# A change to a kernel

A Trainium2 kernel in raw Bass. Each change is traced through the code before it is run; then its result is given, and at the end why.

## The inputs

From the reference program:

~~~python
kernel_name = 'mk_gnn_resnorm_d2_gnn_r8_998bb6'
~~~

The reference program's inputs, by name, type and shape:

~~~text
x: float32 [6250, 256]
src: int32 [106250]
dst: int32 [106250]
L0_gnn_gamma: float32 [256]
L0_gnn_beta: float32 [256]
L0_gnn_W_l: float32 [256, 256]
L0_gnn_b_l: float32 [256]
L0_gnn_W_r: float32 [256, 256]
L1_gnn_W1l: float32 [256, 256]
L1_gnn_b1l: float32 [256]
L1_gnn_W1r: float32 [256, 256]
L1_gnn_W2l: float32 [256, 256]
L1_gnn_b2l: float32 [256]
L1_gnn_W2r: float32 [256, 256]
L1_gnn_W3l: float32 [256, 256]
L1_gnn_b3l: float32 [256]
L1_gnn_W3r: float32 [256, 256]
~~~

## The kernel

This version passes the check below. Parts that the changes do not touch are left out, as marked.

~~~python
from contextlib import ExitStack
import concourse.bass as bass
from concourse import mybir
P = 128
NODES = 6250
D = 256
EDGES = 106250
NT = -(-NODES // P)
NPAD = NT * P
ET = -(-EDGES // P)
EPAD = ET * P
KH = D // P
LAYERS = 4
# ... lines 14 to 21 left out
GP = 112
GC = NG // GP
# ... lines 24 to 27 left out
CHUNK_WIDTH = [P] + [P // 2] * (CH - 1)
CHUNK_BASE = [0] + [min(max(j * P * NODES // EDGES - P // 4, 0), P // 2) for j in range(1, CH)]
KW = GD * NT
PT = 7
# ... lines 32 to 38 left out
AX_X = mybir.AxisListType.X
F16 = mybir.dt.float16
F32 = mybir.dt.float32
I32 = mybir.dt.int32
U32 = mybir.dt.uint32
class Mem:
    def __init__(self, nc, ctx):
        self.nc, self.ctx = nc, ctx
    def sb(self, name, shape, dt=F32):
        return self.ctx.enter_context(self.nc.sbuf_tensor(name, shape, dt))
    def ps(self, name, shape, dt=F32):
        return self.ctx.enter_context(self.nc.psum_tensor(name, shape, dt))
    def sem(self, name):
        return self.ctx.enter_context(self.nc.semaphore(name))
class Shared:
    def __init__(self, mem):
        self.ident = mem.sb("ident", [P, P])
        self.ident16 = mem.sb("ident16", [P, P], F16)
        self.ones = mem.sb("ones", [P, P])
        self.eps = mem.sb("eps", [P, 1])
        self.iota = mem.sb("iota", [P, KW], F16)
        self.vec = mem.sb("vec", [P, 6, D])
        self.key_t = mem.sb("key_t", [P, GW * GP], F16)
        self.lo_t = mem.sb("lo_t", [P, GW * GP], F16)
        self.chunk_src = mem.sb("chunk_src", [P, CC * GP], I32)
# ... lines 64 to 70 stand in the diff
    plan_t = mem.sb("w_plan", [GP, 4, CC])
    first_dst = mem.sb("w_first_dst", [GP, GC])
    row_f = mem.sb("w_row_f", [GP, GC + CC])
    row_i = mem.sb("w_row_i", [GP, GC + CC], I32)
# ... lines 75 to 87 left out
    lo = mem.sb("w_lo", [GP, GC, P])
# ... lines 89 to 91 left out
    ps_t = [mem.ps(f"w_ps{i}", [P, 512]) for i in range(8)]
    made = mem.sem("w_made")
    heads_in = mem.sem("w_heads_in")
    params_in = mem.sem("w_params_in")
# ... lines 96 to 106 left out
    turned = mem.sem("w_turned")
    total_ready = mem.sem("w_total_ready")
# ... lines 109 to 114 stand in the diff
             for i in range(0, n, PER)]
    assert len(BANKS) <= 8
    def wide(columns, n=GC):
        return columns.unsqueeze(2).to_broadcast([GP, n, P])
    with nc.Block() as block:
        @block.sync
        def _(sp):
# ... lines 122 to 130 stand in the diff
                           allow_small_or_imprecise_dtypes=True).then_inc(made, 1)
            nc.gpsimd.memset(sh.ident[:], 0.0).then_inc(made, 1)
            nc.gpsimd.iota(sh.iota[:], pattern=[[1, KW]], base=0, channel_multiplier=0,
                           allow_small_or_imprecise_dtypes=True).then_inc(made, 1)
            nc.gpsimd.memset(sh.ones[:], 1.0).then_inc(made, 1)
            nc.gpsimd.memset(sh.eps[:], EPS).then_inc(made, 1)
# ... lines 137 to 159 left out
        def _(act):
            for c in range(GC + CC):
# ... lines 162 to 174 stand in the diff
                    last = nc.tensor.transpose(ps_t[b][:, c * GP:(c + 1) * GP], source[:, i + c, :],
                                               sh.ident[0:GP, 0:GP])
                last.then_inc(turned, 1)
            pe.wait_ge(total_ready, 1)
            pe.wait_ge(copied, 1)
            nc.tensor.matmul(ps_t[0][0:1, 0:2], sh.ones[0:GP, 0:1], total[:], start=True, stop=True).then_inc(total_done, 1)
        @block.vector
        def _(dve):
            steps = [0]
            def link(ins):
# ... lines 185 to 190 stand in the diff
            for c in range(GC + CC):
                first = first_dst[:, c:c + 1] if c < GC else plan_t[:, 0, c - GC:c - GC + 1]
# ... lines 193 to 195 left out
                                        ALU.is_lt).then_inc(compared, 1)
            dve.wait_ge(ranked, GC + CC)
# ... lines 198 to 203 stand in the diff
            link(nc.vector.scalar_tensor_tensor(out=start_f[:], in0=row_f[:, 0:GC], scalar=float(P), in1=in_row[:],
# ... lines 205 to 210 stand in the diff
            nc.vector.tensor_tensor(chunk_dst[:], pairs[:, :, :, 1], wide(plan_t[:, 2, :], CC),
                                    ALU.subtract).then_inc(chunks_ready, 1)
# ... lines 213 to 219 left out
            link(nc.vector.tensor_scalar(low_bits[:], pairs[:, :, :, 0], P - 1, None, ALU.bitwise_and))
            nc.vector.tensor_copy(lo[:], low_bits[:]).then_inc(lo_ready, 1)
            nc.vector.tensor_scalar(bits[:], pairs[:, :, :, 0], 7, None, ALU.logical_shift_right).then_inc(v, 1)
            steps[0] += 1
# ... lines 224 to 229 stand in the diff
            whole, rest = DT * P // GD // GP, DT * P // GD % GP
            flat = sh.deg[:].rearrange("p c j -> p (c j)")
            link(nc.vector.tensor_reduce(strips_deg[:, 0:1], flat[:, 0:GD * whole], AX_X, ALU.add))
            link(nc.vector.memset(strips_deg[:, 1:2], 0.0))
            link(nc.vector.tensor_reduce(strips_deg[0:rest, 1:2], flat[0:rest, GD * whole:GD * (whole + 1)], AX_X,
                                         ALU.add))
            link(nc.vector.tensor_tensor(total[:, 1:2], total[:, 1:2], strips_deg[:, 0:1], ALU.add))
            link(nc.vector.tensor_tensor(total[:, 1:2], total[:, 1:2], strips_deg[:, 1:2], ALU.add))
            nc.vector.tensor_reduce(total[:, 0:1], flat, AX_X, ALU.add).then_inc(total_ready, 1)
# ... lines 239 to 246 stand in the diff
    agg_dram = nc.dram_tensor("g_agg", (NPAD, D + 1), F32, kind="Internal").ap()
    earlier = mem.sb("g_earlier", [P, P])
    zero = mem.sb("g_zero", [P, D + 1])
    pair = mem.sb("g_pair", [P, 2], I32)
# ... lines 251 to 254 left out
    before = mem.sb("g_before", [P, P])
# ... lines 256 to 267 left out
    stats = mem.sb("g_stats", [P, 6])
    mv = mem.sb("g_mv", [P, 2])
# ... lines 270 to 294 left out
    NODE_STEPS = [11, 4, 4, 11]
# ... lines 296 to 301 left out
    def gpsimd(pool):
# ... lines 303 to 310 left out
        for layer in range(LAYERS):
# ... lines 312 to 314 left out
            with pool.Fori(0, ET) as t:
# ... lines 316 to 322 left out
                pool.indirect_dma_start(
                    out=old[:], out_offset=None, in_=agg_dram,
                    in_offset=bass.IndirectOffsetOnAxis(ap=pair[:, 1:2].bitcast(U32), axis=0),
                    bounds_check=NPAD - 1, oob_is_err=False).then_inc(old_in, 16)
# ... lines 327 to 329 left out
                pool.indirect_dma_start(
                    out=agg_dram, out_offset=bass.IndirectOffsetOnAxis(ap=put_idx[:].bitcast(U32), axis=0),
                    in_=new[:], in_offset=None,
                    bounds_check=NPAD - 1, oob_is_err=False).then_inc(put_out, 16)
# ... lines 334 to 339 stand in the diff
            sp.dma_start(rows(h_dram[0], i), y[:]).then_inc(node_out, 16)
# ... lines 341 to 343 left out
        sp.dma_start(rows(h_dram[0], NT - 1), y[:]).then_inc(node_out, 16)
# ... lines 345 to 374 left out
    def vector(dve):
        def norm(source, at, roots):
            nc.vector.bn_stats(stats[:], source).then_inc(v, 1)
            dve.wait_ge(v, at + 1)
            nc.vector.memset(spare[:], 0.0)
            nc.vector.bn_aggr(mv[:], stats[:]).then_inc(v, 1)
            dve.wait_ge(v, at + 2)
            nc.vector.tensor_scalar_add(col[:, 0:1], mv[:, 1:2], EPS).then_inc(v, 1)
            dve.wait_ge(root, roots)
            nc.vector.reciprocal(col[:, 2:3], col[:, 1:2]).then_inc(v, 1)
            dve.wait_ge(v, at + 4)
            return nc.vector.tensor_scalar(z[:] if source is not y[:] else y[:], source, mv[:, 0:1],
# ... lines 387 to 392 stand in the diff
            norm(h_t[:], at, i + 1).then_inc(v, 1)
            dve.wait_ge(v, at + 5)
            nc.vector.tensor_tensor(z[:], z[:], vec[:, 4, :], ALU.mult).then_inc(v, 1)
            dve.wait_ge(v, at + 6)
            nc.vector.tensor_tensor(z[:], z[:], vec[:, 5, :], ALU.add).then_inc(v, 1)
# ... lines 398 to 400 left out
        for layer in range(LAYERS):
# ... lines 402 to 423 left out
            with dve.Fori(0, NT) as i:
                steps = NODE_STEPS[layer]
# ... lines 426 to 439 left out
                else:
# ... lines 441 to 451 left out
                    nc.vector.reciprocal(col[:, 2:3], col[:, 1:2]).then_inc(v, 1)
                    dve.wait_ge(v, at + 9)
                    nc.vector.tensor_scalar(y[:], z[:], mv[:, 0:1], col[:, 2:3], ALU.subtract,
                                            ALU.mult).then_inc(v, 1)
# ... lines 456 to 458 left out
            if layer == 0:
# ... lines 460 to 466 stand in the diff
                at = t * EDGE_STEPS + v_at_edges(layer)
                pe.wait_ge(v, at + 2)
                nc.tensor.transpose(ps_dst[:], dst_wide[:], ident[:]).then_inc(turned_dst, 1)
# ... lines 470 to 472 left out
            with pe.Fori(0, NT) as i:
                pe.wait_ge(v, i * NODE_STEPS[layer] + v_at_nodes(layer) + 3)
                for k in range(KH):
                    nc.tensor.transpose(ps_turn[:, 0, k, :], mean_t[:, k * P:(k + 1) * P], ident[:])
                    last = nc.tensor.transpose(ps_turn[:, 1, k, :], h_t[:, k * P:(k + 1) * P], ident[:])
                last.then_inc(turn_done, 1)
                pe.wait_ge(ready, 1 + i * 2 + 2 * NT * layer + 1)
                for side in range(2):
                    for k in range(KH):
                        last = nc.tensor.matmul(ps_out[:], turned[:, side, k, :], w[:, layer, side, k, :],
# ... lines 483 to 485 left out
class Strip:
    def __init__(self, layer, half, odd):
        self.layer, self.half, self.odd = layer, half, odd
        self.s = 2 * half + odd
        self.q = layer * NS + self.s
        self.slot = (layer * NS + odd) % 2
        self.index = 0 if self.is_strip(0) else 3 * self.s - 1
    def is_strip(self, s):
        return isinstance(self.s, int) and self.s == s
# ... lines 495 to 515 left out
    strip = Strip(0, (tile - DT + 1) // 2, (tile - DT + 1) % 2) if tile >= DT else Strip(0, tile // 4, tile // 2 % 2)
# ... lines 517 to 519 left out
def for_strips(eng, layer, body):
    body(Strip(layer, 0, 0))
    body(Strip(layer, 0, 1))
    with eng.Fori(0, (NS - 3) // 2) as k:
# ... lines 524 to 533 stand in the diff
    return range(SG * h // NT, SG * (h + 1) // NT)
TURN_AT, ROOT_AT, PROJECT_AT, Y_AT, SQRT_AT, APART = 0, 2, 5, 7, 12, 14
CHUNKS_END, GATHER_OUT_AT = NT - 3, NT - 2
# ... lines 537 to 552 stand in the diff
        self.w = sb("f_w", [P, 2, 2, KH, D])
        self.sums_t = sb("f_sums_t", [P, KH, SW])
        self.sums_g = sb("f_sums_g", [P, KH, P])
        self.msg = sb("f_msg", [P, CH, 2 * D], F16)
        self.hot_dst = sb("f_hot_dst", [P, HD, P], F16)
        self.idx = sb("f_idx", [P, 2, CH], I32)
        self.pace = sb("f_pace", [P, 2])
# ... lines 560 to 603 stand in the diff
        self.a_out = [sem(f"f_a_out{b}") for b in range(2)]
# ... lines 605 to 611 stand in the diff
        self.dst_hot = sem("f_dst_hot")
# ... lines 613 to 619 stand in the diff
        self.y_part = sem("f_y_part")
# ... lines 621 to 623 left out
        self.stat_done = sem("f_stat_done")
        self.var_done = sem("f_var_done")
        self.dev_done = sem("f_dev_done")
        self.rstd_done = sem("f_rstd_done")
# ... lines 628 to 631 left out
    def tensor(self, pe):
        nc, sh = self.nc, self.sh
# ... lines 634 to 641 left out
        def turn(strip, u):
            i = strip.tile(u)
            for k in range(KH):
                for part in range(2):
                    last = nc.tensor.matmul(self.ps_root[:, k, :],
# ... lines 647 to 649 left out
        def project(strip, u):
# ... lines 651 to 663 left out
            for k in range(KH):
                last = nc.tensor.matmul(self.ps_proj[:, 1, :], self.root_t[:, k, :],
                                        self.w[:, strip.layer % 2, 1, k, :], start=(k == 0), stop=(k == KH - 1))
            last.then_inc(self.proj_done, 1)
        def add_chunk(strip, j):
# ... lines 669 to 674 left out
            for k in range(KH):
                for part in range(2):
                    last = nc.tensor.matmul(
# ... lines 678 to 682 left out
        def body(strip, dense=True):
# ... lines 684 to 686 left out
            for h in range(NT):
# ... lines 688 to 697 left out
                if dense:
                    if h == 0:
                        wait(pe, self.agg_out, strip.q)
                        if layer == 0:
                            pe.wait_ge(self.a_built, (SG // 2) * (strip.s + 1))
                        else:
# ... lines 704 to 711 stand in the diff
                                self.ps_agg[:, k, 0:width], self.hp[:, layer % 2, h, part, k * P:(k + 1) * P],
                                self.a_sb[:, b, h, 0:width], start=(h == 0 and part == 0),
                                stop=(h == NT - 1 and part == 1))
                    if h == NT - 1:
                        last.then_inc(self.agg_done, 1)
# ... lines 717 to 720 left out
                        project(done, u)
# ... lines 722 to 732 stand in the diff
            for_strips(pe, layer, body)
        body(Strip(LAYERS, 0, 0), dense=False)
    def scalar(self, act):
        nc, sh = self.nc, self.sh
        def keep(strip, j):
            if j == 0:
                wait(act, self.agg_done, strip.s - 1)
                wait(act, self.a_out[strip.slot], 16 * strip.half)
# ... lines 741 to 744 left out
        def body(strip, dense=True):
            done = strip.before()
            for h in range(NT):
                if done and h == 0:
                    act.wait_ge(self.agg_done, done.q + 1)
                    wait(act, self.proj_done, done.layer * NT + done.index)
                    nc.scalar.activation(self.sums_t[:], self.ps_agg[:, :, 0:SW],
                                         ACT.Copy).then_inc(self.agg_out, 1)
                for u in done.parts if done else ():
                    n = done.done_before(u)
                    if at(h, ROOT_AT, done, u):
                        act.wait_ge(self.turned, n + 1)
                        wait(act, self.proj_done, n)
# ... lines 758 to 764 stand in the diff
                        if g % 2:
                            keep(strip.next(), g // 2)
                if dense and h == GATHER_OUT_AT and not strip.is_strip(0):
                    tiles = strip.layer * (NS - 1) + strip.s
                    act.wait_ge(self.chunk_done, CH * tiles)
                    if done:
# ... lines 771 to 779 stand in the diff
            for_strips(act, layer, body)
        body(Strip(LAYERS, 0, 0), dense=False)
    def gpsimd(self, pool):
        nc, sh = self.nc, self.sh
        def gather(strip):
# ... lines 785 to 788 left out
            for r in range(CH // CS):
# ... lines 790 to 793 left out
                nc.gpsimd.tensor_tensor(self.pace[:, 0:1], self.pace[:, 1:2], self.pace[:, 1:2],
                                        ALU.add).then_inc(self.paced, 1)
# ... lines 796 to 800 left out
        def body(strip):
# ... lines 802 to 812 stand in the diff
    def vector(self, dve):
        nc, sh, vec = self.nc, self.sh, self.sh.vec
        steps = [0]
        def link(ins):
            steps[0] += 1
            ins.then_inc(self.prep, 1)
            dve.wait_ge(self.prep, steps[0])
# ... lines 820 to 832 left out
        def finish(done, u):
            layer, n, i = done.layer, done.done_before(u), done.tile(u)
            norm = layer in NORM_LAYERS
            m = NORM_LAYERS[layer] * NT + done.order(u) if norm else None
            y, z = self.y[:], self.res[:, u, :]
            if layer < LAYERS - 1:
                hi, lo = (self.hp[:, (layer + 1) % 2, bass.ds(i, 1), part, :].rearrange("p a d -> p (a d)")
# ... lines 840 to 848 left out
            def own():
                dve.wait_ge(self.y_part, n + 1)
                nc.vector.scalar_tensor_tensor(out=y, in0=self.ps_proj[:, 1, :],
                                               scalar=self.c_root[:, layer:layer + 1], in1=y, op0=ALU.mult,
                                               op1=ALU.add).then_inc(self.y_done, 1)
            def residual():
                dve.wait_ge(self.res_in[u], 16 * (NORM_LAYERS[layer] * PER_PART[u] + done.turn(u) + 1))
                dve.wait_ge(self.y_done, n + 1)
# ... lines 857 to 873 stand in the diff
                    dve.wait_ge(self.z_done, m + 1)
                    nc.vector.tensor_scalar(hi, z, self.scale[:, 1:2], None, ALU.mult).then_inc(self.hi_done, 1)
                else:
                    dve.wait_ge(self.y_done, n + 1)
                    nc.vector.tensor_scalar_max(hi, y, 0.0).then_inc(self.hi_done, 1)
            def second_part():
                dve.wait_ge(self.hi_done, n + 1)
                source, factor, op = (z, self.scale[:, 1:2], ALU.mult) if norm else (y, 0.0, ALU.max)
                nc.vector.scalar_tensor_tensor(out=lo, in0=source, scalar=factor, in1=hi, op0=op,
                                               op1=ALU.subtract).then_inc(self.piece_done, 1)
            steps = [neighbours, own]
# ... lines 885 to 889 left out
        def body(strip, dense=True):
            done = strip.before()
            steps = {u: finish(done, u) for u in done.parts} if done else {}
            pending = []
            for h in range(NT):
# ... lines 895 to 903 left out
                for u in done.parts if done else ():
# ... lines 905 to 965 stand in the diff
        for layer in range(LAYERS):
            link(nc.vector.tensor_scalar(self.c_sum[:, layer, :], self.deg_n[:], self.c_root[:, layer:layer + 1], None,
                                         ALU.mult))
# ... lines 969 to 972 left out
        body(Strip(LAYERS, 0, 0), dense=False)
    def sync(self, sp):
# ... lines 975 to 990 left out
        def body(strip, dense=True):
# ... lines 992 to 1000 left out
            if done and done.layer in NORM_LAYERS:
                norm = NORM_LAYERS[done.layer]
# ... lines 1003 to 1009 left out
            for u in done.parts if done else ():
                if done.layer in NORM_LAYERS:
                    sp.wait_ge(self.z_done, norm * NT + done.order(u) + 1)
                    sp.dma_start(rows(target, done.tile(u)), self.res[:, u, :]).then_inc(self.z_out[u], 16)
                if done.layer < LAYERS - 1:
                    sp.wait_ge(self.piece_done, done.done_before(u) + 1)
                    sp.dma_start(rows(self.h_dram[done.layer + 1], done.tile(u)),
                                 self.hp[:, (done.layer + 1) % 2, bass.ds(done.tile(u), 1)].rearrange(
# ... lines 1018 to 1043 stand in the diff
                for u in range(3):
                    sp.wait_ge(self.z_out[u], 16 * PER_PART[u])
            for_strips(sp, layer, body)
        body(Strip(LAYERS, 0, 0), dense=False)
        for u in range(3):
            sp.wait_ge(self.z_out[u], 2 * 16 * PER_PART[u])
def build(nc, x, heads, edges, dst_rows, plan, weights, vectors, out):
    with ExitStack() as ctx:
# ... lines 1052 to 1061 stand in the diff
            dense = pe.value_load(sh.dense[:], min_val=0, max_val=1)
            with pe.If(dense):
                fast.tensor(pe)
# ... lines 1065 to 1094 left out
def kernel(**inputs):
# ... lines 1096 to 1105 left out
    vec = np.stack([np.asarray(inputs[n]) for n in
# ... lines 1107 to 1111 left out
    plan = np.stack([tile_dst, j, tile_dst + np.array(CHUNK_BASE)[j], np.array(CHUNK_WIDTH)[j]], axis=1)
# ... lines 1113 to 1128 left out
~~~

## The check

Each version is built for the chip and then run in the instruction-level simulator with its race detector on. The run must end, and the outputs must be finite and agree with the reference within bounds. A version can fail by a data race, a semaphore race, a deadlock, NaN or inf, wrong values, a read of memory that it has not written, or a refusal by the build. The simulator fills memory that was never written with NaN and refuses most reads of bytes that still belong to an earlier tile.

## Change 1, to the kernel above

~~~diff
--- before.py
+++ after.py
@@ -64,7 +64,139 @@
         self.chunk_dst = mem.sb("chunk_dst", [P, CC * GP])
         self.deg = mem.sb("deg", [GP, GC, GD])
         self.dense = mem.sb("dense", [1, 1], I32)
-def find_windows(nc, mem, sh, heads, edges, dst_rows, plan, vectors):
+def wait(eng, sem, value):
+    if isinstance(value, int) and value <= 0:
+        return
+    eng.wait_ge(sem, value)
+class Features:
+    def __init__(self, nc, mem, part, shared, x, weights):
+        self.nc, self.sh, self.x, self.weights = nc, shared, x, weights
+        sb, sem = mem.sb, mem.sem
+        self.h_dram = [nc.dram_tensor(f"h_dram{i}", (NPAD, 2 * D), F16, kind="Internal").ap()
+                       for i in range(LAYERS)]
+        self.hp = sb("hp", [P, 2, NT, 2, D], F16)
+        self.scale = sb("scale", [P, LAYERS])
+        self.c_root = sb("c_root", [P, LAYERS])
+        self.h_out = sem("h_out")
+        sb, sem, ps = part.sb, part.sem, part.ps
+        self.unscale = sb("p_unscale", [P, LAYERS])
+        self.after = sb("p_after", [P, LAYERS])
+        self.bound = sb("p_bound", [P, LAYERS])
+        self.vec_abs = sb("p_vec_abs", [P, 6 * D])
+        self.vec_max = sb("p_vec_max", [P, 6])
+        self.row_max = sb("p_row_max", [P, 2])
+        self.stats = sb("p_stats", [P, PT, 6])
+        self.mv = sb("p_mv", [P, PT, 2])
+        self.dev = sb("p_dev", [P, PT])
+        self.rstd = sb("p_rstd", [P, PT])
+        self.shift = sb("p_shift", [P, PT])
+        work = self.hp[:, 1].rearrange("p t c d -> p (t c d)").bitcast(F32)
+        n = PT * D
+        self.x_tiles = [work[:, b * n:(b + 1) * n].rearrange("p (t d) -> p t d", t=PT) for b in range(2)]
+        self.x_norm = [work[:, (2 + b) * n:(3 + b) * n].rearrange("p (t d) -> p t d", t=PT) for b in range(2)]
+        self.w_abs = work[:, 4 * n:4 * n + 8 * D]
+        self.x_in = [sem(f"p_x_in{b}") for b in range(2)]
+        self.bound_in = sem("p_bound_in")
+        self.steps_done = sem("p_steps_done")
+        self.abs_done = sem("p_abs_done")
+        self.rows_done = sem("p_rows_done")
+        self.x_var = sem("p_x_var")
+        self.x_dev = sem("p_x_dev")
+        self.x_shift = sem("p_x_shift")
+        self.x_normed = sem("p_x_normed")
+        self.x_pieces = sem("p_x_pieces")
+        self.steps = 0
+    def link(self, dve, ins):
+        self.steps += 1
+        ins.then_inc(self.steps_done, 1)
+        dve.wait_ge(self.steps_done, self.steps)
+    def load_weights(self, sp):
+        sp.dma_start(self.w_abs, self.weights[:, 1:3].rearrange("p l s k d -> p (l s k d)")).then_inc(self.bound_in, 16)
+    def load(self, sp, it):
+        wait(sp, self.x_normed, it - 1)
+        sp.dma_start(self.x_tiles[it % 2], self.x[it * PT * P:(it + 1) * PT * P, :].rearrange(
+            "(t p) d -> p t d", p=P)).then_inc(self.x_in[it % 2], 16)
+    def store(self, sp, it):
+        sp.wait_ge(self.x_pieces, it + 1)
+        sp.dma_start(self.h_dram[0][it * PT * P:(it + 1) * PT * P, :].rearrange("(t p) d -> p t d", p=P),
+                     self.hp[:, 0, it * PT:(it + 1) * PT].rearrange("p t c d -> p t (c d)")
+                     ).then_inc(self.h_out, 16)
+    def sum_rows(self, pe, bank):
+        pe.wait_ge(self.abs_done, 1)
+        for j in range(8):
+            last = self.nc.tensor.matmul(bank[:, (j // 4) * D:(j // 4 + 1) * D], self.sh.ones[:],
+                                         self.w_abs[:, j * D:(j + 1) * D], start=(j % 4 == 0), stop=(j % 4 == 3))
+        last.then_inc(self.rows_done, 1)
+    def magnitudes(self, dve):
+        nc, vec = self.nc, self.sh.vec
+        dve.wait_ge(self.bound_in, 16)
+        nc.vector.tensor_scalar(self.w_abs.bitcast(I32), self.w_abs.bitcast(I32), 0x7FFFFFFF, None,
+                                ALU.bitwise_and).then_inc(self.abs_done, 1)
+        self.link(dve, nc.vector.tensor_scalar(
+            self.vec_abs[:].bitcast(I32), vec[:].rearrange("p v d -> p (v d)").bitcast(I32), 0x7FFFFFFF, None,
+            ALU.bitwise_and))
+        self.link(dve, nc.vector.tensor_reduce(self.vec_max[:], self.vec_abs[:].rearrange("p (v d) -> p v d", v=6),
+                                               AX_X, ALU.max))
+    def scales(self, dve, bank):
+        nc, vec, top = self.nc, self.sh.vec, float(D) ** 0.5
+        def link(ins):
+            self.link(dve, ins)
+        dve.wait_ge(self.rows_done, 1)
+        link(nc.vector.tensor_reduce(self.row_max[:], bank[:].rearrange("p (l d) -> p l d", l=2), AX_X, ALU.max))
+        link(nc.vector.scalar_tensor_tensor(out=self.bound[:, 0:1], in0=self.vec_max[:, 4:5], scalar=top,
+                                            in1=self.vec_max[:, 5:6], op0=ALU.mult, op1=ALU.add))
+        link(nc.vector.memset(self.bound[:, 1:2], top))
+        link(nc.vector.scalar_tensor_tensor(out=self.bound[:, 2:3], in0=self.row_max[:, 0:1], scalar=top,
+                                            in1=self.vec_max[:, 1:2], op0=ALU.mult, op1=ALU.add))
+        link(nc.vector.scalar_tensor_tensor(out=self.bound[:, 3:4], in0=self.row_max[:, 1:2],
+                                            scalar=self.bound[:, 2:3], in1=self.vec_max[:, 2:3], op0=ALU.mult,
+                                            op1=ALU.add))
+        link(nc.vector.tensor_scalar_max(self.bound[:], self.bound[:], 1e-20))
+        link(nc.vector.tensor_scalar(self.bound[:].bitcast(I32), self.bound[:].bitcast(I32), 0x7F800000, None,
+                                     ALU.bitwise_and))
+        link(nc.vector.tensor_scalar_mul(self.unscale[:], self.bound[:], 2.0 ** -14))
+        link(nc.vector.reciprocal(self.scale[:], self.unscale[:]))
+        link(nc.vector.memset(self.after[:], 1.0))
+        link(nc.vector.tensor_copy(self.after[:, 1:3], self.scale[:, 2:4]))
+        link(nc.vector.tensor_tensor(self.c_root[:], self.unscale[:], self.after[:], ALU.mult))
+        for row, factor in ((1, self.after[:, 1:2]), (2, self.after[:, 2:3]), (4, self.scale[:, 0:1]),
+                            (5, self.scale[:, 0:1])):
+            link(nc.vector.tensor_scalar(vec[:, row, :], vec[:, row, :], factor, None, ALU.mult))
+    def measure(self, dve, it):
+        xt = self.x_tiles[it % 2]
+        dve.wait_ge(self.x_in[it % 2], 16 * (it // 2 + 1))
+        for t in range(PT):
+            last = self.nc.vector.bn_stats(self.stats[:, t, :], xt[:, t, :])
+        self.link(dve, last)
+        wait(dve, self.x_normed, it)
+        for t in range(PT):
+            last = self.nc.vector.bn_aggr(self.mv[:, t, :], self.stats[:, t, :])
+        last.then_inc(self.x_var, 1)
+    def deviations(self, act, it):
+        act.wait_ge(self.x_var, it + 1)
+        self.nc.scalar.activation(self.dev[:], self.mv[:, :, 1], ACT.Sqrt, bias=self.sh.eps[:]).then_inc(self.x_dev, 1)
+    def factors(self, dve, it):
+        dve.wait_ge(self.x_dev, it + 1)
+        self.link(dve, self.nc.vector.reciprocal(self.rstd[:], self.dev[:]))
+        self.nc.vector.scalar_tensor_tensor(out=self.shift[:], in0=self.mv[:, :, 0], scalar=-1.0, in1=self.rstd[:],
+                                            op0=ALU.mult, op1=ALU.mult).then_inc(self.x_shift, 1)
+    def norm(self, act, it):
+        act.wait_ge(self.x_shift, it + 1)
+        wait(act, self.x_pieces, it - 1)
+        for t in range(PT):
+            last = self.nc.scalar.activation(self.x_norm[it % 2][:, t, :], self.x_tiles[it % 2][:, t, :],
+                                             ACT.Identity, bias=self.shift[:, t:t + 1], scale=self.rstd[:, t:t + 1])
+        last.then_inc(self.x_normed, 1)
+    def pieces(self, dve, it):
+        nc, vec, xn = self.nc, self.sh.vec, self.x_norm[it % 2]
+        hi, lo = (self.hp[:, 0, it * PT:(it + 1) * PT, part, :] for part in range(2))
+        dve.wait_ge(self.x_normed, it + 1)
+        self.link(dve, nc.vector.tensor_tensor(xn, xn, vec[:, 4:5, :].to_broadcast([P, PT, D]), ALU.mult))
+        self.link(dve, nc.vector.tensor_tensor(xn, xn, vec[:, 5:6, :].to_broadcast([P, PT, D]), ALU.add))
+        self.link(dve, nc.vector.tensor_scalar_max(hi, xn, 0.0))
+        nc.vector.scalar_tensor_tensor(out=lo, in0=xn, scalar=0.0, in1=hi, op0=ALU.max,
+                                       op1=ALU.subtract).then_inc(self.x_pieces, 1)
+def find_windows(nc, mem, sh, feat, heads, edges, dst_rows, plan, vectors):
     heads_i = mem.sb("w_heads_i", [GP, ET], I32)
     heads_f = mem.sb("w_heads_f", [GP, ET])
     below = mem.sb("w_below", [GP, 2, ET])
@@ -109,6 +241,8 @@
     total_done = mem.sem("w_total_done")
     copied = mem.sem("w_copied")
     PER = 4
+    BATCHES = NT // PT
+    FIRST, SECOND = 2, 2
     TURNS = ((chunks_ready, chunk_src, CC, sh.chunk_src), (chunks_ready, chunk_dst, CC, sh.chunk_dst),
              (lo_ready, lo, GW, sh.lo_t), (key_ready, key, GW, sh.key_t))
     BANKS = [(ready, source, i, min(PER, n - i), target) for ready, source, n, target in TURNS
@@ -122,9 +256,15 @@
             sp.dma_start(heads_i[:], heads).then_inc(heads_in, 16)
             sp.dma_start(plan_t[:].rearrange("p a c -> p (a c)"), plan.rearrange("p a c -> p (a c)")
                          ).then_inc(heads_in, 16)
+            feat.load_weights(sp)
             sp.dma_start(sh.vec[:].rearrange("p v d -> p (v d)"),
                          vectors.rearrange("p v d -> p (v d)")).then_inc(params_in, 16)
-            sp.wait_ge(params_in, 16)
+            for it in range(BATCHES):
+                feat.load(sp, it)
+                if it >= 2:
+                    feat.store(sp, it - 2)
+            feat.store(sp, BATCHES - 2)
+            feat.store(sp, BATCHES - 1)
         @block.gpsimd
         def _(pool):
             nc.gpsimd.iota(first_dst[:], pattern=[[GD * GP, GC]], base=0, channel_multiplier=GD,
@@ -162,13 +302,20 @@
                 act.wait_ge(compared, c + 1)
                 nc.scalar.activation(below[:, c % 2, :], below[:, c % 2, :], ACT.Copy,
                                      accum_out=row_f[:, c:c + 1]).then_inc(ranked, 1)
+            for it in range(FIRST + SECOND):
+                feat.deviations(act, it)
+                feat.norm(act, it)
             for b, (_, _, i, n, target) in enumerate(BANKS):
                 act.wait_ge(turned, b + 1)
                 nc.scalar.activation(target[:, i * GP:(i + n) * GP], ps_t[b][:, 0:n * GP],
                                      ACT.Copy).then_inc(copied, 1)
+            for it in range(FIRST + SECOND, BATCHES):
+                feat.deviations(act, it)
+                feat.norm(act, it)
         @block.tensor
         def _(pe):
             pe.wait_ge(made, 7)
+            feat.sum_rows(pe, ps_t[7])
             for b, (ready, source, i, n, _) in enumerate(BANKS):
                 pe.wait_ge(ready, 1)
                 for c in range(n):
@@ -185,6 +332,14 @@
                 steps[0] += 1
                 ins.then_inc(v, 1)
                 dve.wait_ge(v, steps[0])
+            def batches(start, end):
+                for it in range(start, end + 1):
+                    if it < end:
+                        feat.measure(dve, it)
+                    if it > start:
+                        feat.pieces(dve, it - 1)
+                    if it < end:
+                        feat.factors(dve, it)
             dve.wait_ge(heads_in, 32)
             link(nc.vector.tensor_copy(heads_f[:], heads_i[:]))
             dve.wait_ge(made, 1)
@@ -198,6 +353,10 @@
             link(nc.vector.tensor_scalar(row_f[:], row_f[:], -1.0, 0.0, ALU.add, ALU.max))
             link(nc.vector.tensor_tensor(row_f[:, GC:GC + CC], row_f[:, GC:GC + CC], plan_t[:, 1, :], ALU.add))
             nc.vector.tensor_copy(row_i[:], row_f[:]).then_inc(rows_ready, 1)
+            dve.wait_ge(params_in, 16)
+            feat.magnitudes(dve)
+            feat.scales(dve, ps_t[7])
+            batches(0, FIRST)
             dve.wait_ge(rows_in, 16 * GC)
             link(nc.vector.tensor_tensor(rel[:], row_dst[:], wide(first_dst[:]), ALU.is_lt))
             link(nc.vector.tensor_reduce(in_row[:], rel[:], AX_X, ALU.add))
@@ -205,6 +364,7 @@
                                                 op0=ALU.mult, op1=ALU.add))
             link(nc.vector.tensor_scalar(start_f[:], start_f[:], float(EPAD - P), 2.0, ALU.min, ALU.mult))
             nc.vector.tensor_copy(start_i[:], start_f[:]).then_inc(starts_ready, 1)
+            batches(FIRST, FIRST + SECOND)
             dve.wait_ge(chunks_in, 16 * CC)
             pairs = chunk[:].rearrange("p c (e t) -> p c e t", t=2)
             link(nc.vector.tensor_copy(chunk_src[:], pairs[:, :, :, 0]))
@@ -224,6 +384,7 @@
             link(nc.vector.tensor_tensor(rel[:], pairs[:, :, :, 1], wide(first_dst[:]), ALU.subtract))
             nc.vector.scalar_tensor_tensor(out=key[:], in0=rel[:], scalar=float(NT), in1=bits[:], op0=ALU.mult,
                                            op1=ALU.add).then_inc(key_ready, 1)
+            batches(FIRST + SECOND, BATCHES)
             for j in range(GD):
                 link(nc.vector.tensor_scalar(row_dst[:].bitcast(F32), rel[:], float(j), None, ALU.is_equal))
                 link(nc.vector.tensor_reduce(sh.deg[:, :, j], row_dst[:].bitcast(F32), AX_X, ALU.add))
@@ -239,8 +400,9 @@
             dve.wait_ge(total_done, 1)
             link(nc.vector.tensor_scalar(both[:], ps_t[0][0:1, 0:2], float(EPAD), None, ALU.is_equal))
             link(nc.vector.tensor_tensor(sh.dense[:], both[:, 0:1], both[:, 1:2], ALU.mult))
-def general(nc, mem, shared, x, edges, weights, out):
-    ident, vec = shared.ident, shared.vec
+def general(nc, mem, shared, x, edges, weights, vectors, out):
+    ident = shared.ident
+    vec = mem.sb("g_vec", [P, 6, D])
     w = mem.sb("g_w", [P, LAYERS, 2, KH, D])
     w_in = mem.sem("g_w_in")
     h_dram = [nc.dram_tensor(f"g_h{i}", (NPAD, D), F32, kind="Internal").ap() for i in range(LAYERS)]
@@ -334,6 +496,7 @@
     def sync(sp):
         sp.dma_start(w[:].rearrange("p l s k d -> p (l s k d)"),
                      weights.rearrange("p l s k d -> p (l s k d)")).then_inc(w_in, 16)
+        sp.dma_start(vec[:].rearrange("p v d -> p (v d)"), vectors.rearrange("p v d -> p (v d)")).then_inc(w_in, 16)
         sp.dma_start(h_t[:], rows(x, 0)).then_inc(node_in, 16)
         with sp.Fori(0, NT - 1) as i:
             sp.wait_ge(v, i * PREP_STEPS + 1 + PREP_STEPS)
@@ -387,6 +550,7 @@
                                            col[:, 2:3], ALU.subtract, ALU.mult)
         nc.vector.memset(msg[:, D:D + 1], 1.0)
         nc.vector.memset(zero[:], 0.0).then_inc(v, 1)
+        dve.wait_ge(w_in, 32)
         with dve.Fori(0, NT) as i:
             at = i * PREP_STEPS + 1
             dve.wait_ge(node_in, 16 * i + 16)
@@ -460,7 +624,7 @@
                 roots += NT
     def tensor(pe):
         pe.wait_ge(ready, 1)
-        pe.wait_ge(w_in, 16)
+        pe.wait_ge(w_in, 32)
         for layer in range(LAYERS):
             first = ET * layer
             with pe.Fori(0, ET) as t:
@@ -524,10 +688,6 @@
         body(Strip(layer, k + 1, 0))
         body(Strip(layer, k + 1, 1))
     body(Strip(layer, (NS - 1) // 2, 0))
-def wait(eng, sem, value):
-    if isinstance(value, int) and value <= 0:
-        return
-    eng.wait_ge(sem, value)
 def chunk_at(h):
     return range(-(-h * CH // CHUNKS_END), min(CH, -(-(h + 1) * CH // CHUNKS_END)))
 def groups_at(h):
@@ -537,16 +697,15 @@
 LEAD = 3
 NORM_LAYERS = {0: 0, LAYERS - 1: 1}
 class Fast:
-    def __init__(self, nc, mem, shared, x, weights, out):
+    def __init__(self, nc, mem, shared, features, x, weights, out):
         self.nc, self.mem, self.x, self.weights, self.out = nc, mem, x, weights, out
         self.sh = shared
         self.a_dram = nc.dram_tensor("f_a_dram", (NS, P, NT * SW), F16, kind="Internal").ap()
         self.x1_dram = nc.dram_tensor("f_x1_dram", (NPAD, D), F32, kind="Internal").ap()
-        self.h_dram = [nc.dram_tensor(f"f_h_dram{i}", (NPAD, 2 * D), F16, kind="Internal").ap()
-                       for i in range(LAYERS)]
+        self.h_dram, self.hp, self.scale, self.c_root = features.h_dram, features.hp, features.scale, features.c_root
+        self.h_out = features.h_out
         self.deg_dram = nc.dram_tensor("f_deg_dram", (NPAD,), F32, kind="Internal").ap()
         sb, ps, sem = mem.sb, mem.ps, mem.sem
-        self.hp = sb("f_hp", [P, 2, NT, 2, D], F16)
         self.a_sb = sb("f_a", [P, 2, NT, SW], F16)
         self.hot_key = sb("f_hot_key", [P, HOTS, KW], F16)
         self.hot_lo = sb("f_hot_lo", [P, HOTS, P], F16)
@@ -560,44 +719,22 @@
         self.root_t = sb("f_root_t", [P, KH, P])
         self.y = sb("f_y", [P, D])
         self.res = sb("f_res", [P, 3, D])
-        self.stats = sb("f_stats", [P, PT, 6])
-        self.mv = sb("f_mv", [P, PT, 2])
-        self.dev = sb("f_dev", [P, PT])
-        self.rstd = sb("f_rstd", [P, PT])
+        self.stats = sb("f_stats", [P, 6])
+        self.mv = sb("f_mv", [P, 2])
+        self.dev = sb("f_dev", [P, 1])
+        self.rstd = sb("f_rstd", [P, 1])
         self.carry = sb("f_carry", [P, 1])
         self.deg_n = sb("f_deg_n", [P, NT])
         self.rdeg = sb("f_rdeg", [P, NT])
         self.c_sum = sb("f_c_sum", [P, LAYERS, NT])
-        self.c_root = sb("f_c_root", [P, LAYERS])
-        self.scale = sb("f_scale", [P, LAYERS])
-        self.unscale = sb("f_unscale", [P, LAYERS])
-        self.after = sb("f_after", [P, LAYERS])
-        self.bound = sb("f_bound", [P, LAYERS])
-        self.vec_max = sb("f_vec_max", [P, 6])
-        self.row_max = sb("f_row_max", [P, 2])
-        work = self.hp[:, 1].rearrange("p t c d -> p (t c d)").bitcast(F32)
-        n = PT * D
-        self.x_tiles = [work[:, b * n:(b + 1) * n].rearrange("p (t d) -> p t d", t=PT) for b in range(2)]
-        self.x_norm = [work[:, (2 + b) * n:(3 + b) * n].rearrange("p (t d) -> p t d", t=PT) for b in range(2)]
-        self.w_abs = work[:, 4 * n:4 * n + 8 * D]
-        self.vec_abs = work[:, 4 * n + 8 * D:4 * n + 14 * D]
         self.ps_agg = ps("f_ps_agg", [P, KH, 512])
         self.ps_gather = ps("f_ps_gather", [P, KH, 512])
         self.ps_build = [ps(f"f_ps_build{b}", [P, 512]) for b in range(2)]
         self.ps_proj = ps("f_ps_proj", [P, 2, D])
         self.ps_root = ps("f_ps_root", [P, KH, P])
-        self.x_in = [sem(f"f_x_in{b}") for b in range(2)]
         self.deg_out = sem("f_deg_out")
         self.deg_in = sem("f_deg_in")
         self.prep = sem("f_prep")
-        self.abs_done = sem("f_abs_done")
-        self.rows_done = sem("f_rows_done")
-        self.x_var = sem("f_x_var")
-        self.x_dev = sem("f_x_dev")
-        self.x_scaled = sem("f_x_scaled")
-        self.x_shifted = sem("f_x_shifted")
-        self.x_read = sem("f_x_read")
-        self.x_pieces = sem("f_x_pieces")
         self.hot_done = sem("f_hot_done")
         self.counted = sem("f_counted")
         self.a_built = sem("f_a_built")
@@ -605,7 +742,6 @@
         self.a_in = [sem(f"f_a_in{b}") for b in range(2)]
         self.agg_done = sem("f_agg_done")
         self.agg_out = sem("f_agg_out")
-        self.h_out = sem("f_h_out")
         self.idx_ready = sem("f_idx_ready")
         self.paced = sem("f_paced")
         self.msg_in = [sem(f"f_msg_in{i}") for i in range(CH)]
@@ -613,7 +749,6 @@
         self.chunk_done = sem("f_chunk_done")
         self.gather_out = sem("f_gather_out")
         self.w_in = sem("f_w_in")
-        self.bound_in = sem("f_bound_in")
         self.turned = sem("f_turned")
         self.root_out = sem("f_root_out")
         self.proj_done = sem("f_proj_done")
@@ -704,8 +839,6 @@
                             pe.wait_ge(self.a_in[b], 16 * (strip.uses((layer - 1) * NS) + 1))
                     if strip.is_strip(0) and layer:
                         pe.wait_ge(self.piece_done, (layer - 1) * NT + finished_at(h))
-                    elif strip.is_strip(0):
-                        pe.wait_ge(self.x_pieces, h // PT + 1)
                     for k in range(KH):
                         for part in range(2):
                             last = nc.tensor.matmul(
@@ -722,11 +855,6 @@
                 if dense and layer == 0 and not strip.is_strip(NS - 1):
                     for g in groups_at(h):
                         count(strip.next(), g)
-        pe.wait_ge(self.abs_done, 1)
-        for j in range(8):
-            last = nc.tensor.matmul(self.ps_proj[:, j // 4, :], sh.ones[:], self.w_abs[:, j * D:(j + 1) * D],
-                                    start=(j % 4 == 0), stop=(j % 4 == 3))
-        last.then_inc(self.rows_done, 1)
         for g in range(SG):
             count(Strip(0, 0, 0), g)
         for layer in range(LAYERS):
@@ -758,7 +886,7 @@
                         nc.scalar.activation(self.root_t[:], self.ps_root[:], ACT.Copy).then_inc(self.root_out, 1)
                     if at(h, SQRT_AT, done, u) and done.layer in NORM_LAYERS:
                         act.wait_ge(self.var_done, NORM_LAYERS[done.layer] * NT + done.order(u) + 1)
-                        nc.scalar.activation(self.dev[:, 0:1], self.mv[:, 0, 1:2], ACT.Sqrt,
+                        nc.scalar.activation(self.dev[:], self.mv[:, 1:2], ACT.Sqrt,
                                              bias=sh.eps[:]).then_inc(self.dev_done, 1)
                 if dense and strip.layer == 0 and not strip.is_strip(NS - 1):
                     for g in groups_at(h):
@@ -771,9 +899,6 @@
                         act.wait_ge(self.proj_done, done.layer * NT + done.index + len(done.parts))
                     nc.scalar.activation(self.sums_g[:], self.ps_gather[:, :, 0:P],
                                          ACT.Copy).then_inc(self.gather_out, 1)
-        for it in range(NT // PT):
-            act.wait_ge(self.x_var, it + 1)
-            nc.scalar.activation(self.dev[:], self.mv[:, :, 1], ACT.Sqrt, bias=sh.eps[:]).then_inc(self.x_dev, 1)
         for j in range(SG // 2):
             keep(Strip(0, 0, 0), j)
         for layer in range(LAYERS):
@@ -802,11 +927,6 @@
             if not strip.is_strip(0):
                 gather(strip)
         nc.gpsimd.memset(self.pace[:], 0.0).then_inc(self.paced, 1)
-        for it in range(NT // PT):
-            xn = self.x_norm[it % 2]
-            pool.wait_ge(self.x_scaled, it + 1)
-            nc.gpsimd.tensor_tensor(xn, xn, sh.vec[:, 5:6, :].to_broadcast([P, PT, D]),
-                                    ALU.add).then_inc(self.x_shifted, 1)
         for layer in range(LAYERS):
             pool.wait_ge(self.h_out, 16 * (NT // PT + NT * layer))
             for_strips(pool, layer, body)
@@ -857,17 +977,17 @@
                 nc.vector.tensor_tensor(y, y, z, ALU.add).then_inc(self.res_done, 1)
             def statistics():
                 dve.wait_ge(self.res_done, m + 1)
-                nc.vector.bn_stats(self.stats[:, 0, :], y).then_inc(self.stat_done, 1)
+                nc.vector.bn_stats(self.stats[:], y).then_inc(self.stat_done, 1)
             def variance():
                 dve.wait_ge(self.stat_done, m + 1)
                 nc.vector.memset(self.carry[:], 0.0)
-                nc.vector.bn_aggr(self.mv[:, 0, :], self.stats[:, 0, :]).then_inc(self.var_done, 1)
+                nc.vector.bn_aggr(self.mv[:], self.stats[:]).then_inc(self.var_done, 1)
             def deviation():
                 dve.wait_ge(self.dev_done, m + 1)
-                nc.vector.reciprocal(self.rstd[:, 0:1], self.dev[:, 0:1]).then_inc(self.rstd_done, 1)
+                nc.vector.reciprocal(self.rstd[:], self.dev[:]).then_inc(self.rstd_done, 1)
             def normed():
                 dve.wait_ge(self.rstd_done, m + 1)
-                nc.vector.tensor_scalar(z, y, self.mv[:, 0, 0:1], self.rstd[:, 0:1], ALU.subtract,
+                nc.vector.tensor_scalar(z, y, self.mv[:, 0:1], self.rstd[:], ALU.subtract,
                                         ALU.mult).then_inc(self.z_done, 1)
             def first_part():
                 if norm:
@@ -905,61 +1025,6 @@
                     step = h - Y_AT - APART * done.parts.index(u)
                     if 0 <= step < len(steps[u]) and steps[u][step]:
                         steps[u][step]()
-        top = float(D) ** 0.5
-        dve.wait_ge(self.bound_in, 16)
-        nc.vector.tensor_scalar(self.w_abs.bitcast(I32), self.w_abs.bitcast(I32), 0x7FFFFFFF, None,
-                                ALU.bitwise_and).then_inc(self.abs_done, 1)
-        link(nc.vector.tensor_scalar(self.vec_abs.bitcast(I32), vec[:].rearrange("p v d -> p (v d)").bitcast(I32),
-                                     0x7FFFFFFF, None, ALU.bitwise_and))
-        link(nc.vector.tensor_reduce(self.vec_max[:], self.vec_abs.rearrange("p (v d) -> p v d", v=6), AX_X, ALU.max))
-        dve.wait_ge(self.rows_done, 1)
-        link(nc.vector.tensor_reduce(self.row_max[:], self.ps_proj[:], AX_X, ALU.max))
-        link(nc.vector.scalar_tensor_tensor(out=self.bound[:, 0:1], in0=self.vec_max[:, 4:5], scalar=top,
-                                            in1=self.vec_max[:, 5:6], op0=ALU.mult, op1=ALU.add))
-        link(nc.vector.memset(self.bound[:, 1:2], top))
-        link(nc.vector.scalar_tensor_tensor(out=self.bound[:, 2:3], in0=self.row_max[:, 0:1], scalar=top,
-                                            in1=self.vec_max[:, 1:2], op0=ALU.mult, op1=ALU.add))
-        link(nc.vector.scalar_tensor_tensor(out=self.bound[:, 3:4], in0=self.row_max[:, 1:2],
-                                            scalar=self.bound[:, 2:3], in1=self.vec_max[:, 2:3], op0=ALU.mult,
-                                            op1=ALU.add))
-        link(nc.vector.tensor_scalar_max(self.bound[:], self.bound[:], 1e-20))
-        link(nc.vector.tensor_scalar(self.bound[:].bitcast(I32), self.bound[:].bitcast(I32), 0x7F800000, None,
-                                     ALU.bitwise_and))
-        link(nc.vector.tensor_scalar_mul(self.unscale[:], self.bound[:], 2.0 ** -14))
-        link(nc.vector.reciprocal(self.scale[:], self.unscale[:]))
-        link(nc.vector.memset(self.after[:], 1.0))
-        link(nc.vector.tensor_copy(self.after[:, 1:3], self.scale[:, 2:4]))
-        link(nc.vector.tensor_tensor(self.c_root[:], self.unscale[:], self.after[:], ALU.mult))
-        for row, factor in ((1, self.after[:, 1:2]), (2, self.after[:, 2:3]), (4, self.scale[:, 0:1]),
-                            (5, self.scale[:, 0:1])):
-            link(nc.vector.tensor_scalar(vec[:, row, :], vec[:, row, :], factor, None, ALU.mult))
-        def pieces(it):
-            xn = self.x_norm[it % 2]
-            hi, lo = (self.hp[:, 0, it * PT:(it + 1) * PT, part, :] for part in range(2))
-            dve.wait_ge(self.x_shifted, it + 1)
-            link(nc.vector.tensor_scalar_max(hi, xn, 0.0))
-            nc.vector.scalar_tensor_tensor(out=lo, in0=xn, scalar=0.0, in1=hi, op0=ALU.max,
-                                           op1=ALU.subtract).then_inc(self.x_pieces, 1)
-        for it in range(NT // PT):
-            xt, xn = self.x_tiles[it % 2], self.x_norm[it % 2]
-            dve.wait_ge(self.x_in[it % 2], 16 * (it // 2 + 1))
-            for t in range(PT):
-                last = nc.vector.bn_stats(self.stats[:, t, :], xt[:, t, :])
-            link(last)
-            for t in range(PT):
-                last = nc.vector.bn_aggr(self.mv[:, t, :], self.stats[:, t, :])
-            last.then_inc(self.x_var, 1)
-            if it:
-                pieces(it - 1)
-            dve.wait_ge(self.x_dev, it + 1)
-            link(nc.vector.reciprocal(self.rstd[:], self.dev[:]))
-            for t in range(PT):
-                last = nc.vector.tensor_scalar(xn[:, t, :], xt[:, t, :], self.mv[:, t, 0:1], self.rstd[:, t:t + 1],
-                                               ALU.subtract, ALU.mult)
-            last.then_inc(self.x_read, 1)
-            dve.wait_ge(self.x_read, it + 1)
-            nc.vector.tensor_tensor(xn, xn, vec[:, 4:5, :].to_broadcast([P, PT, D]), ALU.mult).then_inc(self.x_scaled, 1)
-        pieces(NT // PT - 1)
         dve.wait_ge(self.deg_in, 16)
         link(nc.vector.tensor_scalar_max(self.rdeg[:], self.deg_n[:], 1.0))
         link(nc.vector.reciprocal(self.deg_n[:], self.rdeg[:]))
@@ -1018,26 +1083,12 @@
                                      "p a c d -> p (a c d)")).then_inc(self.h_out, 16)
             if dense and layer == 0 and not strip.is_strip(NS - 1):
                 store_a(strip.next())
-        def store_x(it):
-            sp.wait_ge(self.x_pieces, it + 1)
-            sp.dma_start(self.h_dram[0][it * PT * P:(it + 1) * PT * P, :].rearrange("(t p) d -> p t d", p=P),
-                         self.hp[:, 0, it * PT:(it + 1) * PT].rearrange("p t c d -> p t (c d)")
-                         ).then_inc(self.h_out, 16)
-        sp.dma_start(self.w_abs, self.weights[:, 1:3].rearrange("p l s k d -> p (l s k d)")).then_inc(self.bound_in, 16)
         load_w(0)
         sp.dma_start(self.deg_dram.rearrange("(c p j) -> p c j", c=GC, p=GP),
                      self.sh.deg[:]).then_inc(self.deg_out, 16)
-        for it in range(NT // PT):
-            wait(sp, self.x_read, it - 1)
-            sp.dma_start(self.x_tiles[it % 2], self.x[it * PT * P:(it + 1) * PT * P, :].rearrange(
-                "(t p) d -> p t d", p=P)).then_inc(self.x_in[it % 2], 16)
-            if it == 1:
-                sp.wait_ge(self.deg_out, 16)
-                with nc.allow_non_contiguous_dma(reason="one degree per partition and node tile"):
-                    sp.dma_start(self.deg_n[:], self.deg_dram.rearrange("(t p) -> p t", p=P)).then_inc(self.deg_in, 16)
-            if it:
-                store_x(it - 1)
-        store_x(NT // PT - 1)
+        sp.wait_ge(self.deg_out, 16)
+        with nc.allow_non_contiguous_dma(reason="one degree per partition and node tile"):
+            sp.dma_start(self.deg_n[:], self.deg_dram.rearrange("(t p) -> p t", p=P)).then_inc(self.deg_in, 16)
         store_a(Strip(0, 0, 0))
         for layer in range(LAYERS):
             if layer == LAYERS - 1:
@@ -1052,10 +1103,11 @@
         mem = Mem(nc, ctx)
         sh = Shared(mem)
         with ExitStack() as part:
-            find_windows(nc, Mem(nc, part), sh, heads, edges, dst_rows, plan, vectors)
+            features = Features(nc, mem, Mem(nc, part), sh, x, weights)
+            find_windows(nc, Mem(nc, part), sh, features, heads, edges, dst_rows, plan, vectors)
         with ExitStack() as part:
-            other = general(nc, Mem(nc, part), sh, x, edges, weights, out)
-        fast = Fast(nc, mem, sh, x, weights, out)
+            other = general(nc, Mem(nc, part), sh, x, edges, weights, vectors, out)
+        fast = Fast(nc, mem, sh, features, x, weights, out)
         block = ctx.enter_context(nc.Block())
         @block.tensor
         def _(pe):
~~~

### Trace

1. The diff, in order.
 - `wait` moves up. A new `Features` class owns `hp`, `scale`, `c_root`, `h_out` (kept) and the `p_*` buffers and semaphores (scoped to find_windows).
 - find_windows gains `feat`, with BATCHES = NT // PT = 49 // 7 = 7 and FIRST = SECOND = 2.
 - Sync: loads `w_abs`, drops its `params_in` wait, and adds x loads and h_dram stores.
 - Scalar: batches 0..3 before the bank copies, 4..6 after.
 - Tensor: `sum_rows` into `ps_t[7]`.
 - Vector: magnitudes, scales and three `batches` calls.
 - general: its own `g_vec`, and `w_in` up to 32.
 - Fast: takes the features' buffers, loses its prologue on five engines, and shrinks `stats/mv/dev/rstd` to one tile.
 - build: creates Features before find_windows.

2. Allocation. `hp` is 2·49·2·256·2 = 100352 bytes a partition and was in Fast before; now it is also live beside find_windows and general. The largest printed window buffers are `below` (2·831·4 = 6648), two head tables of 3324 each, and `p_vec_abs` (6144). general's printed `g_w` is 16384 and `g_vec` 6144. The full sums cannot be formed, but the Trainium skill's SBUF page gives about 208 KiB usable, and the printed tables leave much room. Inside Features all `mem` allocations come before all `part` ones, so nesting holds.

3. The `work` view. n = 7·256 = 1792. The x tiles take 0..2n and x_norm 2n..4n = 7168. `w_abs` takes 7168..9216 of 12544. No two overlap, and none touches `hp[:, 0]`, which `pieces` writes.

4. Could SP hang? Its order is load0, load1, load2 (x_normed ≥ 1), store0 (x_pieces ≥ 1), load3 (≥ 2), store1 (≥ 2), load4 (≥ 3), store2 (≥ 3), load5, store3, load6, store4, store5, store6. No wait of SP needs a load that SP issues behind it, so SP cannot cycle by itself.

5. Vector against Scalar.
 - `batches(0,2)`: measure0, factors0, measure1, pieces0, factors1, pieces1.
 - measure1 waits x_normed ≥ 1, and norm0 needs only factors0. pieces1 waits x_normed ≥ 2, from norm1, whose `x_pieces` wait is 0.
 - Scalar then sits at deviations2 while Vector handles rows_in and starts_ready.
 - `batches(2,4)`: measure2 (x_normed ≥ 2, met), factors2, measure3, pieces2, factors3, pieces3. norm2 needs x_pieces ≥ 1 and norm3 ≥ 2, both met.
 - Scalar goes on to the bank copies, which need chunks_ready, lo_ready and key_ready. Vector issues all of these before `batches(4,7)`.
 - measure4 needs load4 and x_normed ≥ 4, both met. deviations4 follows the copies. The last trip, pieces6, waits x_normed ≥ 7. No cycle.

6. The start of PE. `sum_rows` waits `abs_done`, produced after `rows_ready` on Vector; scales waits `rows_done`. PE first waits made ≥ 7. If a missing increment of `made` came from a later Vector line it would cycle, but the five visible ones are all in the gpsimd block; the rest are left out. Nothing printed shows a cycle.

7. Does Scalar read `eps` before gpsimd writes it? deviations has no `made` wait. But `x_var` follows Vector's `rows_done` wait, and `rows_done` comes from a PE that waited made ≥ 7. The chain reaches Scalar.

8. `ps_t[7]`. Two groups share the bank: start at j = 0 and j = 4. The second start clears the bits of the whole bank, but not the data, as the PSUM page of the Trainium skill says; group 0 is already complete after j = 3. Vector reads the bank in a linked tensor_reduce, before it raises any of the ready semaphores that PE waits for before transposing. So a later transpose into bank 7 is ordered after the read.

9. Reuse of the x buffers.
 - load(it) overwrites the tile of it−2 after x_normed ≥ it−1, that is, after norm(it−2). The bn_stats of that batch were linked earlier.
 - norm(it) writes `x_norm[it % 2]` after x_pieces ≥ it−1, so after pieces(it−2)'s final read.

10. The small tiles.
 - `mv`: bn_aggr(it) waits x_normed ≥ it; norm(it−1) followed x_shift, so both the shift read and deviations' read are done.
 - `stats`: bn_stats(it+1) follows factors(it)'s x_dev wait, which implies the bn_aggr have completed.
 - `rstd`, `shift`: rewritten after x_normed ≥ it.
 - `dev`: Sqrt(it) waits x_var ≥ it+1, after the linked reciprocal of it−1.

11. Semaphore arithmetic. Each `x_in[b]` gets its next load only after the preceding norm on that buffer, so 16·(it//2+1) cannot be met early. `steps_done` has one incrementer with its own counter, apart from `v`. `h_out` totals 16·7 before pool's wait in layer 0, which is 16·(7+0). `bound_in` and `params_in` each have one DMA and are waited for in full by Vector before magnitudes reads `w_abs` and `vec`.

12. Operands and values. `Identity` computes x·rstd + shift with shift = −mean·rstd, both [P,1] pointers: the same value as (x − mean)·rstd. ScalarE allows per-partition scale and bias. The multiply by `vec` row 4 and add of row 5 follow the scaling of those rows in scales, before any `pieces`. The hi/lo split is unchanged.

13. The removed waits. Fast's tensor no longer waits `x_pieces` for `hp[:, 0]`. SP in the window block waits x_pieces ≥ 7 through store6, and Fast runs in a later Block; the printed scoping already reuses window SBUF across that boundary. Stores may still be in flight, but the kept `pool.wait_ge(self.h_out, ...)` guards gathers from h_dram. The x and w_abs regions in `hp[:, 1]` are fully consumed: their DMAs were awaited by Vector, and norm6 before pieces6.

14. Fast's remainder. `self.mv[:, 0:1]`, `self.rstd[:]` and `self.dev[:]` match their new shapes. `unscale` and `after` are gone from Fast; no printed Fast line uses them. deg_n is loaded after deg_out ≥ 16 and awaited by `deg_in`.

15. general. The shared `vec` is now scaled in place, so values would be wrong if general kept it; it loads `g_vec` from `vectors` instead. Vector waits w_in ≥ 32 before its node loop, and PE waits 32, so no partial sum of two DMAs meets a wait. Other users are in omitted lines.

16. Weighing. The riskiest new access is ACT's rewrite of `x_norm` and Vector's rewrite of `mv`/`rstd`/`shift` across batches; `wait(act, self.x_pieces, it - 1)` and `wait(dve, self.x_normed, it)` close them. The three-engine order runs through all seven batches without a cycle. Left over are the omitted `made` increments and the untotalled space. The forecast is a pass.

Verdict before the run: it passes the check (chance of passing: 83 in 100).

### Result

The version passed the check.

## Why change 1 passed

A near version failed with a data race:

~~~text
RaceCondition: Single-core race (core 0)
READ(vec) without proper synchronization with prior op WRITE(vec) that updates w_params_in to 16, but this READ only waited on w_params_in >= 0. The prior op is SDMA packets on HWDGE queue of SP (qSPDynamicHW) engines 0,1,2,3,4,5,6,7,8,9,10,11,12,13,14,15 (#3 on engine 0).
Prior Instruction I-55 :  SP DMACopy out=[dt.float32@vec_set:[[1536, 128], [1, 1536]]] in=[dt.float32@in_vectors_dram_set:[[1536, 128], [1, 1536]]] queue=qSPDynamicHW mode=Copy oob_is_err=True cce_op=AluOpType.bypass single_packet=False ant_dge_precooked=True  update:S[w_params_in]+=16
[cut]
~~~

From that version to this one:

~~~diff
--- before.py
+++ after.py
@@ -354,4 +354,5 @@
             link(nc.vector.tensor_tensor(row_f[:, GC:GC + CC], row_f[:, GC:GC + CC], plan_t[:, 1, :], ALU.add))
             nc.vector.tensor_copy(row_i[:], row_f[:]).then_inc(rows_ready, 1)
+            dve.wait_ge(params_in, 16)
             feat.magnitudes(dve)
             feat.scales(dve, ps_t[7])
~~~

The place most likely to break is the first read of `vec`. Before the change SP ended its part of the window block with `sp.wait_ge(params_in, 16)`, and the printed readers of `sh.vec`, in Fast and in `general`, ran in the later block. The change drops that wait and moves the first read into the window block: `feat.magnitudes` reads `vec` on Vector.

Inside `magnitudes` the only DMA wait is `dve.wait_ge(self.bound_in, 16)`, which covers `w_abs`, not `vec`. `load_weights` is issued on SP just before the `vec` load, but that does not order the `vec` write before this read: by the DMA page of the Trainium skill, the full count of a DMA's own semaphore is what shows that its data landed. What protects the read is `dve.wait_ge(params_in, 16)` before `feat.magnitudes(dve)`.

The near version lacks exactly that line. Its message names the write, the SP DMA that updates `w_params_in` to 16, and says the READ waited only on `w_params_in >= 0`. The part shown does not print the reading instruction; likely it is the `bitwise_and` over `vec` in `magnitudes`. The rule, that the full count of the producing DMA's own semaphore is what shows that its data landed, comes from the skill page; that the READ had not waited for it comes from the message.

The x-batch order among SP, Scalar and Vector also closes on its own waits. The chip was not run.

The trace in hindsight. The forecast was right. The deciding step is 11, which says `bound_in` and `params_in` "are waited for in full by Vector before magnitudes reads `w_abs` and `vec`". Step 1 noted the dropped SP wait, but step 13, on removed waits, did not return to it, and step 16 ranked the `x_norm` and `mv`/`rstd`/`shift` rewrites as riskiest instead.

Recounted: 100352 bytes for `hp`, 12544 floats in `work`, 7 batches, `h_out` 16·7 = 112.

Step 6 rested on left-out `made` increments and step 2 on an untotalled space sum; the pass settles both for the build and simulator. Step 2's list of the largest printed window buffers also passes over `w_lo`, 512·GC bytes a partition, with `NG`, which sets GC, left out.

To carry over. When a change moves the first read of a DMA-loaded buffer into an earlier block and drops another engine's wait for that load, check that the reading engine still waits on that load's own semaphore, itself or through another engine that has waited on it; a wait on a DMA issued before it on the same queue does not cover it.
